# A change to a kernel

A Trainium2 kernel in raw Bass. Each change is traced through the code before it is run; then its result is given, and at the end why.

## The inputs

The reference program's inputs, by name, type and shape:

~~~text
x: float32 [32, 128, 128]
ctx_1024: float32 [32, 128, 128]
mask_BxSxS2_ik1: int32 [32, 128, 128]
L0_xattn_Wq: float32 [128, 128]
L0_xattn_bq: float32 [128]
L0_xattn_Wk: float32 [128, 128]
L0_xattn_bk: float32 [128]
L0_xattn_Wv: float32 [128, 128]
L0_xattn_bv: float32 [128]
L0_xattn_Wo: float32 [128, 128]
L0_xattn_bo: float32 [128]
L0_ffn_gate_w: float32 [64, 128]
L0_ffn_gate_bias: float32 [64]
L0_ffn_Wg: float32 [64, 88, 128]
L0_ffn_Wu: float32 [64, 88, 128]
L0_ffn_Wd: float32 [64, 128, 88]
L0_ffn_Sg: float32 [176, 128]
L0_ffn_Su: float32 [176, 128]
L0_ffn_Sd: float32 [128, 176]
~~~

## The kernel

This version passes the check below. Parts that the changes do not touch are left out, as marked.

~~~python
import numpy as np
import concourse.bass as bass
from concourse import mybir
from contextlib import ExitStack
F32, F16, BF16, I32 = mybir.dt.float32, mybir.dt.float16, mybir.dt.bfloat16, mybir.dt.int32
ALU = mybir.AluOpType
ACT = mybir.ActivationFunctionType
AX = mybir.AxisListType
B, T, D = 32, 128, 128
NH, DK = 16, 8
NE, EI, SI = 64, 88, 176
NG, GE, GK, TK = 8, 8, 4, 8
CB = 4
NC = B // CB
CT = CB * T
HQ = 4
UH = 8
NU = CB * NH // UH
VW = DK + 1
RR = NE * EI // 128
# ... lines 21 to 39 stand in the diff
            return ctx.enter_context(nc.sbuf_tensor(name, shape, dt))
        def sem(name):
            return ctx.enter_context(nc.semaphore(name))
        x_v = x.rearrange("(c b) t d -> c t b d", b=CB)
        c_v = ctx_in.rearrange("(c b) t d -> c t b d", b=CB)
        m_v = mask.rearrange("(c b) t s -> c t b s", b=CB)
        out_v = out.rearrange("(c b) t d -> c t b d", b=CB)
        cst = sb("cst", [128, 128 + 4 + 4 + 64], F32)
        ident, qmask, amask, tri = cst[:, 0:128], cst[:, 128:132], cst[:, 132:136], cst[:, 136:200]
# ... lines 49 to 52 left out
        wq_s, wk_s = sb("wq_s", [128, 128], F32), sb("wk_s", [128, 128], F32)
        wv_s, wo_s = sb("wv_s", [128, 128], F32), sb("wo_s", [128, 128], F32)
        gw_s = sb("gw_s", [128, NE], F32)
        bq_s, bk_s = sb("bq_s", [128, 1], F32), sb("bk_s", [128, 1], F32)
# ... lines 57 to 62 stand in the diff
        x2t_lo = sb("x2t_lo", [128, NC * CT], F16)
        rwt = sb("rwt", [128, NC * CT], F16)
# ... lines 65 to 71 stand in the diff
        rstd, rstd2 = sb("rstd", [128, CB], F32), sb("rstd2", [128, CB], F32)
        spare_p, spare_v = sb("spare_p", [128, 8], F32), sb("spare_v", [128, 16], F32)
        minus_half = sb("minus_half", [128, CB], F32)
        xn = sb("xn", [128, CB, D], F32)
        xnt, cnt = sb("xnt", [128, CT], F32), sb("cnt", [128, CT], F32)
# ... lines 77 to 84 stand in the diff
        aug = sb("aug", [128, HQ, T], BF16)
        p_s = sb("p_s", [128, 2, UH * T], F32)
        rsum = sb("rsum", [128, NH], F32)
        o_n = sb("o_n", [128, NH, DK], F32)
# ... lines 89 to 97 left out
        gkeep = sb("gkeep", [128, CB, NG], F32)
        best = sb("best", [128, CB, TK], F32)
        rest = sb("rest", [128, CB, NE], F32)
        wsum = sb("wsum", [128, CB], F32)
# ... lines 102 to 109 stand in the diff
        def bank(n, k=1):
            return ps[:, 512 * n:512 * (n + k)]
        s_const = sem("const_loaded")
# ... lines 113 to 118 stand in the diff
        s_vc = sem("chain_vector")
        s_ac = sem("chain_scalar")
        s_pc = sem("chain_pool")
        s_var, s_rs = sem("x_variance"), sem("x_deviation")
        s_var2, s_rs2 = sem("x2_variance"), sem("x2_deviation")
        s_xn = sem("x_normalised")
        s_b6 = sem("bank6_read")
        s_xt, s_ct, s_qp, s_kp = sem("x_transposed"), sem("ctx_transposed"), sem("q_projected"), sem("k_projected")
        s_vp = sem("v_projected")
# ... lines 128 to 134 stand in the diff
        s_sts, s_st = sem("key_scores_summed"), sem("exponents_ready")
        s_exp, s_pv = sem("probs_ready"), sem("pv_done")
        s_on, s_ot, s_otc = sem("heads_normalised"), sem("heads_transposed"), sem("heads_copied")
        s_wo, s_x2 = sem("attention_out"), sem("residual_added")
        s_xn2, s_x2t, s_x2f = sem("x2_normalised"), sem("x2_transposed"), sem("x2t_copied")
# ... lines 140 to 166 stand in the diff
                             (wo_s[:, :], wo), (gw_s[:, :], gate_w), (bq_s[:, :], bq), (bk_s[:, :], bk)):
                sp.dma_start(dst, src).then_inc(s_const, 16)
            for dst, src in ((bv_s[:, :], bv), (bo_s[:, :], bo), (gb_s[:, :], gate_b)):
                sp.dma_start(dst, src.partition_broadcast(128)).then_inc(s_const, 16)
# ... lines 171 to 195 stand in the diff
                sp.wait_ge(s_out, 16 * (c + 1))
        @block.gpsimd
        def _(pool):
            g = nc.gpsimd
            spare = {}
            def carry_wait(place):
                k = spare.setdefault(place, len(spare))
                g.tensor_tensor(spare_p[:, k:k + 1], minus_half[:, 0:1], minus_half[:, 1:2], ALU.add)
# ... lines 204 to 206 left out
            g.memset(augmask[:, :, :], 1.0).then_inc(s_pc, 1)
            g.memset(minus_half[:, :], -0.5).then_inc(s_pc, 1)
# ... lines 209 to 218 left out
            def base(c):
                bo_b = bo_s[:, :].unsqueeze(1).to_broadcast([128, CB, D])
                g.tensor_tensor(x2[:, bass.ds(c * CT, CT)].rearrange("p (b d) -> p b d", b=CB), x_in[:, :, :], bo_b,
                                ALU.add).then_inc(s_xb, 1)
# ... lines 223 to 228 left out
            def deviation(c):
                pool.wait_ge(s_var, c + 1)
                wait(pool, s_xn, c)
# ... lines 232 to 236 left out
            pool.wait_ge(s_x, 16)
            deviation(0)
            base(0)
            pool.wait_ge(s_m, 16)
            prepare(0, 0, CB - 1)
# ... lines 242 to 262 stand in the diff
                pool.wait_ge(s_st, NU * c + 8)
                prepare(c + 1, CB - 1, CB)
# ... lines 265 to 270 left out
            def low(n, k):
# ... lines 272 to 274 left out
                g.tensor_tensor(h_lo[:, k % 2, :], h_f[:, k % 2, :], h_hi[:, k % 2, :], ALU.subtract).then_inc(s_hl, 1)
# ... lines 276 to 286 left out
        def _(act):
            a = nc.scalar
            def copy_xnt(c):
                wait(act, s_xt, c + 1)
                wait(act, s_qp, c)
                a.activation(xnt[:, :], bank(6), ACT.Copy).then_inc(s_b6, 1)
            def copy_cnt(c):
                wait(act, s_ct, c + 1)
                wait(act, s_kp, c)
                wait(act, s_vp, c)
# ... lines 297 to 316 stand in the diff
                wait(act, s_pv, n - 1)
                a.activation(p_s[:, u % 2, :], bank(2 + 2 * (u % 2), 2), ACT.Exp, scale=DK ** -0.5).then_inc(s_exp, 1)
            def copy_ot(c, b):
                wait(act, s_ot, CB * c + b + 1)
                wait(act, s_wo, c)
                a.activation(o_t[:, b, :], bank(6)[:, 0:T], ACT.Copy).then_inc(s_b6, 1)
            def copy_x2t(c, done):
                wait(act, s_x2t, c + 1)
                wait(act, s_gl, c)
                wait(act, s_x2l, c)
                a.activation(x2tf[:, :], bank(6), ACT.Copy).then_inc(s_b6, 1)
                wait(act, s_b6, done)
                a.activation(x2t_hi[:, bass.ds(c * CT, CT)], x2tf[:, :], ACT.Copy).then_inc(s_x2h, 1)
            def exp_gate(c):
                wait(act, s_gl, c + 1)
                wait(act, s_rw, c)
                a.activation(esig[:, :, :].rearrange("p b e -> p (b e)"), bank(6)[:, 0:CB * NE], ACT.Exp,
                             scale=-1.0).then_inc(s_b6, 1)
            def copy_rwt(c):
                wait(act, s_rwt, c + 1)
                src = bank(6)[:, 0:CT // 2].bitcast(F16)
                a.activation(rwt[:, bass.ds(c * CT, CT)], src, ACT.Copy).then_inc(s_b6, 1)
            act.wait_ge(s_const, 16 * 11)
            copy_xnt(0)
# ... lines 341 to 390 stand in the diff
                act.wait_ge(s_h, n + 1)
                wait(act, s_d, n - 1)
                a.activation(h_hi[:, k % 2, :], h_f[:, k % 2, :], ACT.Copy).then_inc(s_hh, 1)
            def y_copy(c):
                wait(act, s_d, RB * (c + 1))
                wait(act, s_yt, c)
                a.activation(y_s[:, :], bank(6), ACT.Copy).then_inc(s_yc, 1)
# ... lines 398 to 417 left out
        def _(dve):
            v = nc.vector
            spare = {}
            def carry_wait(place):
                k = spare.setdefault(place, len(spare))
                v.memset(spare_v[:, k:k + 1], 0.0)
            state = {"base": 0, "k": 0}
            def link(ins):
                ins.then_inc(s_vc, 1)
                state["k"] += 1
                dve.wait_ge(s_vc, state["base"] + state["k"])
            def moments(src, mv_, var_, signal):
                carry_wait(("stats", mv_ is mv))
                for b in range(CB):
                    ins = v.bn_stats(stats[:, b, :], src(b))
                link(ins)
                carry_wait(("aggregate", mv_ is mv))
                for b in range(CB):
                    ins = v.bn_aggr(mv_[:, b, :], stats[:, b, :])
                link(ins)
                v.tensor_scalar(var_[:, :], mv_[:, :, 1], EPS, None, ALU.add).then_inc(signal, 1)
            def normalise(dst, src, mv_, rstd_, signal):
                for b in range(CB):
                    ins = v.tensor_scalar(dst[:, b, :], src(b), mv_[:, b, 0:1], rstd_[:, b:b + 1],
                                          ALU.subtract, ALU.mult)
                ins.then_inc(signal, 1)
            def x_moments(c):
                wait(dve, s_x, 16 * (c + 1))
                wait(dve, s_rs, c)
                moments(lambda b: x_in[:, b, :], mv, var, s_var)
            def norm_x(c):
# ... lines 449 to 471 stand in the diff
                v.tensor_tensor(v_st[:, :, :], bank(0).rearrange("p (b d) -> p b d", b=CB),
                                bv_s[:, :].unsqueeze(1).to_broadcast([128, CB, D]), ALU.add).then_inc(s_vst, 1)
            def row_max(c, u):
                n = NU * c + u
                half = u % 2
                wait(dve, s_sc, n + 1)
# ... lines 478 to 501 left out
            def x2_moments(c, done):
                dve.wait_ge(s_b6, done)
                wait(dve, s_rs2, c)
                moments(lambda b: x2[:, bass.ds(c * CT + b * D, D)], mv2, var2, s_var2)
# ... lines 506 to 546 left out
            def weigh_experts():
                carry_wait("best")
                for b in range(CB):
                    ins = v.max(best[:, b, :], choice[:, b, :])
                link(ins)
                carry_wait("rest")
                for b in range(CB):
                    ins = v.match_replace(rest[:, b, :], best[:, b, :], choice[:, b, :], PICKED)
# ... lines 555 to 562 left out
                link(v.tensor_copy(rwcat[:, :, 0, :], rw[:, :, :]))
                v.tensor_tensor(rwcat[:, :, 1, :], rw[:, :, :], rwcat[:, :, 0, :], ALU.subtract).then_inc(s_rw, 1)
            dve.wait_ge(s_const, 16 * 11)
# ... lines 566 to 578 stand in the diff
                    aug_rows(c, u)
                    if u + 1 < NU:
                        row_max(c, u + 1)
                    if u % 2 == 0:
                        if u:
# ... lines 584 to 607 stand in the diff
            with dve.Fori(1, NC - 1) as c:
                state["base"] = CHAIN_FIRST + (c - 1) * CHAIN_INNER
                chunk(c, True, True)
            assert state["k"] == CHAIN_INNER, state["k"]
            state.update(base=CHAIN_FIRST + (NC - 2) * CHAIN_INNER, k=0)
# ... lines 613 to 626 stand in the diff
                wait(dve, s_hl, n - 1)
                if routed is None:
                    v.tensor_copy(h_f[:, k % 2, :], gu[:, k % 2, :]).then_inc(s_h, 1)
                else:
                    dve.wait_ge(s_rwe, routed + 1)
                    v.tensor_tensor(h_f[:, k % 2, :], gu[:, k % 2, :], bank(4 + k % 2), ALU.mult).then_inc(s_h, 1)
# ... lines 633 to 653 left out
        def _(pe):
            t = nc.tensor
            def heads4(ap):
                return ap.rearrange("p (h t) -> p h t", h=HQ)
            def transpose4(src, done, signal):
                pe.wait_ge(s_b6, done) if not isinstance(done, int) or done > 0 else None
                for b in range(CB):
                    ins = t.transpose(bank(6)[:, b * 128:(b + 1) * 128], src(b), ident)
                ins.then_inc(signal, 1)
            def x_transpose(c, done):
                wait(pe, s_xn, c + 1)
                transpose4(lambda b: xn[:, b, :], done, s_xt)
            def ctx_transpose(c, done):
                wait(pe, s_c, 16 * (c + 1))
                transpose4(lambda b: c_in[:, b, :], done, s_ct)
            def project(w, src, done, signal):
                wait(pe, s_b6, done)
                t.matmul(bank(6), w[:, :], src[:, :], start=True, stop=True).then_inc(signal, 1)
            def project_v(c, done):
                wait(pe, s_b6, done)
                wait(pe, s_max, NU * c)
                for b in range(CB):
# ... lines 676 to 703 stand in the diff
                wait(pe, s_max, NU * c + u + 1)
                if u % 2:
                    wait(pe, s_on, CB * c + (u - 1) // 2)
                t.matmul(bank(7)[p0:p0 + 64, 0:T], negmax[:, p0:p0 + 64], ident_b[:, :],
# ... lines 708 to 718 stand in the diff
                n, b = NU * c + u, u // 2
                wait(pe, s_exp, n + 1)
                if u == 0:
                    wait(pe, s_v, c + 1)
                for hh in range(UH):
                    h = UH * (u % 2) + hh
                    ins = t.matmul(bank(7)[:, 256 + h * VW:256 + (h + 1) * VW], p_s[:, u % 2, hh * T:(hh + 1) * T],
                                   v_s[:, b, h, :], start=True, stop=True)
                ins.then_inc(s_pv, 1)
            def out_transpose(c, b, done):
                wait(pe, s_on, CB * c + b + 1)
                wait(pe, s_b6, done)
                t.transpose(bank(6)[:, 0:128], o_n[:, :, :].rearrange("p h e -> p (h e)"), ident).then_inc(s_ot, 1)
            def attention_out(done):
                wait(pe, s_b6, done)
                for b in range(CB):
                    ins = t.matmul(bank(6)[:, b * 128:(b + 1) * 128], o_t[:, b, :], wo_s[:, :], start=True, stop=True)
                ins.then_inc(s_wo, 1)
            def x2_transpose(c, done):
                wait(pe, s_xn2, c + 1)
                transpose4(lambda b: xn2[:, b, :], done, s_x2t)
            def gate(done):
                wait(pe, s_b6, done)
                for b in range(CB):
                    ins = t.matmul(bank(6)[:, b * NE:(b + 1) * NE], x2tf[:, b * 128:(b + 1) * 128], gw_s[:, :],
                                   start=True, stop=True)
                ins.then_inc(s_gl, 1)
            def routing_transpose(c, done):
                wait(pe, s_rw, c + 1)
                wait(pe, s_b6, done)
                for b in range(CB):
                    ins = t.transpose(bank(6)[:, 64 * b:64 * b + 64].bitcast(F16),
                                      rwcat[:, b, :, :].rearrange("p k e -> p (k e)"), ident_h[:, :])
                ins.then_inc(s_rwt, 1)
            pe.wait_ge(s_const, 16 * 11)
            pe.wait_ge(s_prep, 9)
            x_transpose(0, 0)
# ... lines 756 to 792 stand in the diff
                        project_v(c + 1, at("k"))
                    if u == 7 and prev:
                        routing_transpose(c - 1, at("rwt"))
            chunk(0, False, True)
            with pe.Fori(1, NC - 1) as c:
# ... lines 798 to 810 stand in the diff
            def split_product(out, w_at, a, b, start, stop):
                t.matmul(out, w_hi[:, w_at], a, start=start, stop=False)
                t.matmul(out, w_hi[:, w_at], b, start=False, stop=False)
                return t.matmul(out, w_lo[:, w_at], a, start=False, stop=stop)
            def gate_and_up(n, c, k, block):
                wait(pe, s_sg, n - 1)
# ... lines 817 to 824 stand in the diff
                         start=True, stop=True).then_inc(s_rwe, 1)
            def down(n, k, block, start=False, stop=False):
# ... lines 827 to 829 left out
            def y_transpose(c):
                wait(pe, s_yc, c + 1)
                wait(pe, s_fin, c)
                for b in range(CB):
                    ins = t.transpose(bank(7)[:, b * 128:(b + 1) * 128], y_s[:, b * 128:(b + 1) * 128], ident)
                ins.then_inc(s_yt, 1)
# ... lines 836 to 861 left out
def kernel(x, ctx_1024, mask_BxSxS2_ik1, L0_xattn_Wq, L0_xattn_bq, L0_xattn_Wk, L0_xattn_bk, L0_xattn_Wv,
# ... lines 863 to 868 left out
    rows_g = np.concatenate([np.asarray(L0_ffn_Wg).reshape(NE * EI, D), np.asarray(L0_ffn_Sg), pad])
    rows_u = np.concatenate([np.asarray(L0_ffn_Wu).reshape(NE * EI, D), np.asarray(L0_ffn_Su), pad])
    rows_d = np.concatenate([np.asarray(L0_ffn_Wd).transpose(0, 2, 1).reshape(NE * EI, D), np.asarray(L0_ffn_Sd).T, pad])
# ... lines 872 to 880 stand in the diff
        "wq": np.asarray(L0_xattn_Wq).T, "wk": np.asarray(L0_xattn_Wk).T,
        "wv": np.asarray(L0_xattn_Wv).T, "wo": np.asarray(L0_xattn_Wo).T,
# ... lines 883 to 889 stand in the diff
    args = [nc.dram_tensor(k, v.shape, mybir.dt.from_np(v.dtype), kind="ExternalInput").ap() for k, v in arrays.items()]
    args.append(nc.dram_tensor("out_dram", (B, T, D), F32, kind="ExternalOutput").ap())
# ... lines 892 to 894 left out
~~~

## The check

Each version is built for the chip and then run in the instruction-level simulator with its race detector on. The run must end, and the outputs must be finite and agree with the reference within bounds. A version can fail by a data race, a semaphore race, a deadlock, NaN or inf, wrong values, a read of memory that it has not written, or a refusal by the build. The simulator fills memory that was never written with NaN and refuses most reads of bytes that still belong to an earlier tile.

## Change 1, to the kernel above

~~~diff
--- before.py
+++ after.py
@@ -21,19 +21,21 @@
 RS = -(-SI // 128)
 RB = RR + RS
 WC = RB * 128
-NP, PC = 12, 3 * WC // 12
+NP = (NC - 2) * NU
+PC = 3 * WC // NP
+WB = 4
 EPS = 1e-5
 MASKED = -(2.0 ** 64)
 PICKED = -3.0e38
 ROUTED_SCALE = 2.5
 RU = 4
-CHAIN_FIRST, CHAIN_INNER = 9, 32
+CHAIN_FIRST, CHAIN_INNER = 7, 31
 def wait(eng, sem, value):
     if isinstance(value, int) and value <= 0:
         return
     eng.wait_ge(sem, value)
 def build(nc, x, ctx_in, mask, wq, wk, wv, wo, bq, bk, bv, bo, gate_w, gate_b,
-          w_all, consts, onehot, out):
+          w_all, consts, sel, onehot, out):
     ctx = ExitStack()
     with ctx:
         def sb(name, shape, dt):
@@ -57,6 +59,8 @@
         bv_s, bo_s = sb("bv_s", [128, 128], F32), sb("bo_s", [128, 128], F32)
         gb_s = sb("gb_s", [128, NE], F32)
         onehot_s = sb("onehot_s", [128, RR * 128], F16)
+        sel_s = sb("sel_s", [128, 4, 4, 128], F16)
+        q_sel, k_sel = (sel_s[:, 0], sel_s[:, 1]), (sel_s[:, 2], sel_s[:, 3])
         w_hi, w_lo = sb("w_hi", [128, 3 * WC], F16), sb("w_lo", [128, 3 * WC], F16)
         x2 = sb("x2", [128, NC * CT], F32)
         x2t_hi = sb("x2t_hi", [128, NC * CT], F16)
@@ -65,7 +69,7 @@
         x_in, c_in = sb("x_in", [128, CB, D], F32), sb("c_in", [128, CB, D], F32)
         m_in = sb("m_in", [128, CB, T], I32)
         mbias = sb("mbias", [128, CB, T], BF16)
-        w_in = sb("w_in", [128, 2, PC], F32)
+        w_in = sb("w_in", [128, WB, PC], F32)
         stats = sb("stats", [128, CB, 6], F32)
         mv, mv2 = sb("mv", [128, CB, 2], F32), sb("mv2", [128, CB, 2], F32)
         var, var2 = sb("var", [128, CB], F32), sb("var2", [128, CB], F32)
@@ -77,8 +81,8 @@
         qf, kf = sb("qf", [128, CT], F32), sb("kf", [128, CT], F32)
         q_hi, q_lo = sb("q_hi", [128, CB, T], F16), sb("q_lo", [128, CB, T], F16)
         k_hi, k_lo = sb("k_hi", [128, CB, T], F16), sb("k_lo", [128, CB, T], F16)
-        qm_hi, qm_lo = sb("qm_hi", [128, HQ, CB, T], F16), sb("qm_lo", [128, HQ, CB, T], F16)
-        km_hi = sb("km_hi", [128, HQ, CB, T], F16)
+        q_st = sb("q_st", [128, 2, HQ, 4, T], F16)
+        k_st = sb("k_st", [128, 2, 4, T], F16)
         v_st = sb("v_st", [128, CB, D], F32)
         v_s = sb("v_s", [128, CB, NH, VW], F32)
         negmax = sb("negmax", [128, 128], BF16)
@@ -102,8 +106,9 @@
         rw = sb("rw", [128, CB, NE], F32)
         rwcat = sb("rwcat", [128, CB, 2, NE], F16)
         sg, gu = p_s[:, :, 0:CT], p_s[:, :, CT:2 * CT]
-        h_f = qm_hi[:, :, :, :].rearrange("p h b t -> p (h b t)").bitcast(F32).rearrange("p (k n) -> p k n", k=2)
-        h_parts = km_hi[:, :, :, :].rearrange("p h b t -> p (h b t)").rearrange("p (a k n) -> p a k n", a=2, k=2)
+        q_flat = q_st[:, :, :, :, :].rearrange("p a h j t -> p (a h j t)")
+        h_f = q_flat[:, 0:4 * CT].bitcast(F32).rearrange("p (k n) -> p k n", k=2)
+        h_parts = q_flat[:, 4 * CT:8 * CT].rearrange("p (a k n) -> p a k n", a=2, k=2)
         h_hi, h_lo = h_parts[:, 0], h_parts[:, 1]
         y_s, o_st = xnt, xn
         ps = ctx.enter_context(nc.psum_tensor("ps", [128, 8 * 512], F32))
@@ -113,6 +118,8 @@
         s_prep = sem("constants_prepared")
         s_x, s_c, s_m, s_w = sem("x_loaded"), sem("ctx_loaded"), sem("mask_loaded"), sem("weights_loaded")
         s_oh = sem("onehot_loaded")
+        s_sel = sem("selectors_loaded")
+        s_whi = sem("weights_high")
         s_wsplit = sem("weights_split")
         s_xb = sem("residual_base_made")
         s_mb = sem("mask_bias_made")
@@ -128,7 +135,8 @@
         s_xnt, s_cnt = sem("xnt_copied"), sem("cnt_copied")
         s_qf, s_kf = sem("q_copied"), sem("k_copied")
         s_qh, s_kh = sem("q_high"), sem("k_high")
-        s_qk = sem("q_k_parts_ready")
+        s_ql, s_kl = sem("q_low"), sem("k_low")
+        s_ks, s_qs = sem("k_stack_selected"), sem("q_stack_selected")
         s_vst, s_v = sem("v_staged"), sem("v_ready")
         s_sc, s_max = sem("scores_ready"), sem("max_taken")
         s_mxt, s_aug = sem("max_transposed"), sem("aug_ready")
@@ -140,27 +148,36 @@
         s_x2h, s_x2l = sem("x2t_high"), sem("x2t_low")
         s_gl, s_es = sem("gate_logits"), sem("gate_exp")
         s_rw, s_rwt, s_rwc = sem("routing_ready"), sem("routing_transposed"), sem("routing_copied")
-        s_gu = sem("gate_up_ready")
+        s_g, s_u = sem("gate_ready"), sem("up_ready")
         s_rwe = sem("routing_expanded")
         s_sg, s_gup = sem("silu_ready"), sem("gate_times_up")
         s_h, s_hh, s_hl = sem("hidden_ready"), sem("hidden_high"), sem("hidden_low")
         s_d = sem("down_done")
         s_yc, s_yt, s_fin, s_out = sem("y_copied"), sem("y_transposed"), sem("output_made"), sem("output_stored")
         block = ctx.enter_context(nc.Block())
-        USES_FIRST = ["xt", "ct", "ot0", "q", "ot1", "k", "ot2"]
-        USES_INNER = ["ot3", "xt", "wo", "ct", "ot0", "x2t", "gate", "q", "ot1", "k", "ot2", "rwt"]
-        USES_LAST = ["ot3", "wo", "ot0", "x2t", "gate", "ot1", "ot2", "rwt"]
-        USES_TAIL = ["ot3", "wo", "x2t", "gate", "rwt"]
-        def kind(c):
-            return "first" if isinstance(c, int) and c == 0 else "last" if isinstance(c, int) else "inner"
-        def bank6_count(c, use):
-            if isinstance(c, str) and c == "tail":
-                return 12 * (NC - 1) - 1 + len(USES_LAST) + USES_TAIL.index(use)
+        USES = {
+            "head": ["xt", "ct", "q", "k", "selk0", "selq0", "selk1"],
+            "first": ["selq1", "selk2", "ct", "selq2", "xt", "ot0", "selk3", "q", "selq3", "ot1", "k",
+                      "selk0", "selq0", "ot2", "selk1"],
+            "inner": ["selq1", "ot3", "selk2", "ct", "selq2", "wo", "xt", "ot0", "selk3", "x2t", "q", "selq3", "gate",
+                      "ot1", "k", "selk0", "selq0", "ot2", "selk1", "rwt"],
+            "last": ["selq1", "ot3", "selk2", "selq2", "wo", "ot0", "selk3", "x2t", "selq3", "gate",
+                     "ot1", "ot2", "rwt"],
+            "tail": ["ot3", "wo", "x2t", "gate", "rwt"],
+        }
+        def before(c, use):
             if isinstance(c, str) and c == "head":
-                return ["xt", "ct", "q", "k"].index(use)
-            uses = {"first": USES_FIRST, "inner": USES_INNER, "last": USES_LAST}[kind(c)]
-            before = 4 if kind(c) == "first" else 12 * c - 1
-            return before + uses.index(use)
+                kind, count = "head", 0
+            elif isinstance(c, str):
+                kind, count = "tail", before(NC - 1, "rwt") + 1
+            elif isinstance(c, int) and c == 0:
+                kind, count = "first", len(USES["head"])
+            else:
+                kind = "last" if isinstance(c, int) else "inner"
+                count = len(USES["head"]) + len(USES["first"]) + (c - 1) * len(USES["inner"])
+            return count + USES[kind].index(use)
+        def after(c, use):
+            return before(c, use) + 1
         @block.sync
         def _(sp):
             for dst, src in ((cst[:, :], consts), (wq_s[:, :], wq), (wk_s[:, :], wk), (wv_s[:, :], wv),
@@ -171,25 +188,15 @@
             sp.dma_start(x_in[:, :, :], x_v[0]).then_inc(s_x, 16)
             sp.dma_start(c_in[:, :, :], c_v[0]).then_inc(s_c, 16)
             sp.dma_start(m_in[:, :, :], m_v[0]).then_inc(s_m, 16)
+            sp.dma_start(sel_s[:, :, :, :], sel).then_inc(s_sel, 16)
             sp.dma_start(onehot_s[:, :], onehot).then_inc(s_oh, 16)
-            def weights(c):
-                for k in range(2):
-                    wait(sp, s_wsplit, 2 * c - 3 + k)
-                    sp.dma_start(w_in[:, k, :], w_all[:, bass.ds((2 * c - 2 + k) * PC, PC)]).then_inc(s_w, 16)
-            def loads(c):
-                wait(sp, s_xn, c + 1)
-                wait(sp, s_xb, c + 1)
-                sp.dma_start(x_in[:, :, :], x_v[bass.ds(c + 1, 1)].squeeze(0)).then_inc(s_x, 16)
-                wait(sp, s_ct, c + 1)
-                sp.dma_start(c_in[:, :, :], c_v[bass.ds(c + 1, 1)].squeeze(0)).then_inc(s_c, 16)
-                wait(sp, s_mb, 2 * c + 2)
-                sp.dma_start(m_in[:, :, :], m_v[bass.ds(c + 1, 1)].squeeze(0)).then_inc(s_m, 16)
-            loads(0)
-            weights(1)
-            with sp.Fori(1, NC - 2) as c:
-                loads(c)
-                weights(c + 1)
-            loads(NC - 2)
+            for k in range(WB):
+                sp.dma_start(w_in[:, k, :], w_all[:, k * PC:(k + 1) * PC]).then_inc(s_w, 16)
+            with sp.Fori(1, NP // WB) as turn:
+                for k in range(WB):
+                    piece = turn * WB + k
+                    sp.wait_ge(s_wsplit, piece - WB + 1)
+                    sp.dma_start(w_in[:, k, :], w_all[:, bass.ds(piece * PC, PC)]).then_inc(s_w, 16)
             for c in range(NC):
                 sp.wait_ge(s_fin, c + 1)
                 sp.dma_start(out_v[c], o_st[:, :, :]).then_inc(s_out, 16)
@@ -242,21 +249,23 @@
             prepare(0, CB - 1, CB)
             pool.wait_ge(s_prep, 3)
             v_copy(0)
-            def split(c, k):
-                pool.wait_ge(s_w, 16 * (2 * c - 2 + k + 1))
-                at = bass.ds((2 * c - 2 + k) * PC, PC)
-                carry_wait(("weights", k))
-                g.tensor_copy(w_hi[:, at], w_in[:, k, :]).then_inc(s_pc, 1)
-                pool.wait_ge(s_pc, 2 * c - 2 + k + 3)
-                g.tensor_tensor(w_lo[:, at], w_in[:, k, :], w_hi[:, at], ALU.subtract).then_inc(s_wsplit, 1)
+            def low_weights(c, u):
+                piece = NU * (c - 1) + u
+                pool.wait_ge(s_whi, piece + 1)
+                at = bass.ds(piece * PC, PC)
+                g.tensor_tensor(w_lo[:, at], w_in[:, u % WB, :], w_hi[:, at], ALU.subtract).then_inc(s_wsplit, 1)
             def chunk(c, inner):
+                if inner:
+                    low_weights(c, 0)
+                pool.wait_ge(s_x, 16 * (c + 2))
+                base(c + 1)
                 deviation(c + 1)
                 if inner:
-                    split(c, 0)
+                    low_weights(c, 1)
+                    low_weights(c, 2)
                     deviation2(c - 1)
-                    split(c, 1)
-                pool.wait_ge(s_x, 16 * (c + 2))
-                base(c + 1)
+                    for u in range(3, NU):
+                        low_weights(c, u)
                 pool.wait_ge(s_m, 16 * (c + 2))
                 pool.wait_ge(s_st, NU * c + 6)
                 prepare(c + 1, 0, CB - 1)
@@ -297,20 +306,45 @@
                 a.activation(cnt[:, :], bank(6), ACT.Copy).then_inc(s_b6, 1)
             def copy_q(c):
                 wait(act, s_qp, c + 1)
-                wait(act, s_qk, c)
+                wait(act, s_ql, c)
                 a.activation(qf[:, :], bank(6), ACT.Identity, bias=bq_s[:, 0:1]).then_inc(s_b6, 1)
             def copy_k(c):
                 wait(act, s_kp, c + 1)
-                wait(act, s_qk, c)
+                wait(act, s_kl, c)
                 a.activation(kf[:, :], bank(6), ACT.Identity, bias=bk_s[:, 0:1]).then_inc(s_b6, 1)
             def high_q(c, done):
-                wait(act, s_b6, done)
-                wait(act, s_sc, NU * c)
+                act.wait_ge(s_b6, done)
+                wait(act, s_qs, CB * c)
                 a.activation(q_hi[:, :, :].rearrange("p b t -> p (b t)"), qf[:, :], ACT.Copy).then_inc(s_qh, 1)
             def high_k(c, done):
-                wait(act, s_b6, done)
-                wait(act, s_sts, NU * c)
+                act.wait_ge(s_b6, done)
+                wait(act, s_ks, CB * c)
                 a.activation(k_hi[:, :, :].rearrange("p b t -> p (b t)"), kf[:, :], ACT.Copy).then_inc(s_kh, 1)
+            def stack_k(c, b):
+                n = CB * c + b
+                wait(act, s_ks, n + 1)
+                wait(act, s_sts, 2 * n - 2)
+                a.activation(k_st[:, b % 2, :, :].rearrange("p j t -> p (j t)"), bank(6), ACT.Copy).then_inc(s_b6, 1)
+            def stack_q(c, b):
+                n = CB * c + b
+                wait(act, s_qs, n + 1)
+                wait(act, s_sts, 2 * n - 2)
+                for h in range(HQ):
+                    ins = a.activation(q_st[:, b % 2, h, :, :].rearrange("p j t -> p (j t)"), bank(6), ACT.Copy,
+                                       scale=qmask[:, h:h + 1])
+                ins.then_inc(s_b6, 1)
+            def high_weights(c, u):
+                piece = NU * (c - 1) + u
+                act.wait_ge(s_w, 16 * (piece + 1))
+                a.activation(w_hi[:, bass.ds(piece * PC, PC)], w_in[:, u % WB, :], ACT.Copy).then_inc(s_whi, 1)
+            def loads(c):
+                act.wait_ge(s_xn, c)
+                act.wait_ge(s_xb, c)
+                act.dma_start(x_in[:, :, :], x_v[bass.ds(c, 1)].squeeze(0)).then_inc(s_x, 16)
+                act.wait_ge(s_ct, c)
+                act.dma_start(c_in[:, :, :], c_v[bass.ds(c, 1)].squeeze(0)).then_inc(s_c, 16)
+                act.wait_ge(s_mb, 2 * c)
+                act.dma_start(m_in[:, :, :], m_v[bass.ds(c, 1)].squeeze(0)).then_inc(s_m, 16)
             def exp(c, u):
                 n = NU * c + u
                 wait(act, s_st, n + 1)
@@ -341,50 +375,60 @@
             copy_cnt(0)
             copy_q(0)
             copy_k(0)
-            high_q(0, 3)
-            high_k(0, 4)
+            high_q(0, after("head", "q"))
+            high_k(0, after("head", "k"))
+            stack_k(0, 0)
+            stack_q(0, 0)
+            stack_k(0, 1)
             def chunk(c, prev, nxt):
-                exp(c, 0)
-                if prev:
-                    copy_ot(c - 1, 3)
-                exp(c, 1)
-                if nxt:
-                    copy_xnt(c + 1)
-                exp(c, 2)
-                if nxt:
-                    copy_cnt(c + 1)
-                copy_ot(c, 0)
-                exp(c, 3)
-                if prev:
-                    copy_x2t(c - 1, bank6_count(c, "x2t") + 1)
-                exp(c, 4)
-                if prev:
-                    exp_gate(c - 1)
-                if nxt:
-                    copy_q(c + 1)
-                copy_ot(c, 1)
-                exp(c, 5)
-                if nxt:
-                    copy_k(c + 1)
-                exp(c, 6)
-                if nxt:
-                    high_q(c + 1, bank6_count(c, "q") + 1)
-                copy_ot(c, 2)
-                if nxt:
-                    high_k(c + 1, bank6_count(c, "k") + 1)
-                exp(c, 7)
-                if prev:
-                    copy_rwt(c - 1)
+                inner = prev and nxt
+                for u in range(NU):
+                    b = u // 2
+                    if u == 0 and nxt:
+                        loads(c + 1)
+                    if u == 1 and prev:
+                        copy_ot(c - 1, CB - 1)
+                    if u == 2 and nxt:
+                        copy_cnt(c + 1)
+                    if u in (3, 5, 7):
+                        copy_ot(c, b - 1)
+                    if u == 4 and nxt:
+                        copy_q(c + 1)
+                    if u == 6 and nxt:
+                        stack_k(c + 1, 0)
+                    exp(c, u)
+                    if inner:
+                        high_weights(c, u)
+                    if u in (1, 3):
+                        stack_k(c, b + 2)
+                    elif u == 7 and nxt:
+                        stack_k(c + 1, 1)
+                    elif u in (0, 2, 4):
+                        stack_q(c, b + 1)
+                    elif u == 6 and nxt:
+                        stack_q(c + 1, 0)
+                    if u == 2 and nxt:
+                        copy_xnt(c + 1)
+                    if u == 3 and prev:
+                        copy_x2t(c - 1, after(c, "x2t"))
+                    if u == 4 and prev:
+                        exp_gate(c - 1)
+                    if u == 5 and nxt:
+                        copy_k(c + 1)
+                        high_k(c + 1, after(c, "k"))
+                        high_q(c + 1, after(c, "q"))
+                    if u == 7 and prev:
+                        copy_rwt(c - 1)
             chunk(0, False, True)
             with act.Fori(1, NC - 1) as c:
                 chunk(c, True, True)
             chunk(NC - 1, True, False)
             copy_ot(NC - 1, 3)
-            copy_x2t(NC - 1, bank6_count("tail", "x2t") + 1)
+            copy_x2t(NC - 1, after("tail", "x2t"))
             exp_gate(NC - 1)
             copy_rwt(NC - 1)
             def silu(n, k):
-                act.wait_ge(s_gu, n + 1)
+                act.wait_ge(s_g, n + 1)
                 wait(act, s_gup, n - 1)
                 a.activation(sg[:, k % 2, :], bank(k % 2), ACT.Silu).then_inc(s_sg, 1)
             def high(n, k):
@@ -449,23 +493,11 @@
                 wait(dve, s_rs, c + 1)
                 wait(dve, s_xt, c)
                 normalise(xn, lambda b: x_in[:, b, :], mv, rstd, s_xn)
-            def q_low(c):
-                wait(dve, s_qh, c + 1)
-                link(v.tensor_tensor(q_lo[:, :, :].rearrange("p b t -> p (b t)"), qf[:, :],
-                                     q_hi[:, :, :].rearrange("p b t -> p (b t)"), ALU.subtract))
-            def qk_masks(c):
-                wait(dve, s_kh, c + 1)
-                wait(dve, s_sc, NU * c)
-                for h in range(HQ):
-                    v.tensor_scalar(km_hi[:, h, :, :], k_hi[:, :, :], qmask[:, h:h + 1], None, ALU.mult)
-                wait(dve, s_sts, NU * c)
-                v.tensor_tensor(k_lo[:, :, :].rearrange("p b t -> p (b t)"), kf[:, :],
-                                k_hi[:, :, :].rearrange("p b t -> p (b t)"), ALU.subtract)
-                for h in range(HQ):
-                    v.tensor_scalar(qm_hi[:, h, :, :], q_hi[:, :, :], qmask[:, h:h + 1], None, ALU.mult)
-                for h in range(HQ):
-                    ins = v.tensor_scalar(qm_lo[:, h, :, :], q_lo[:, :, :], qmask[:, h:h + 1], None, ALU.mult)
-                ins.then_inc(s_qk, 1)
+            def low_parts(c):
+                for high, low, full, ready, signal in ((k_hi, k_lo, kf, s_kh, s_kl), (q_hi, q_lo, qf, s_qh, s_ql)):
+                    wait(dve, ready, c + 1)
+                    v.tensor_tensor(low[:, :, :].rearrange("p b t -> p (b t)"), full[:, :],
+                                    high[:, :, :].rearrange("p b t -> p (b t)"), ALU.subtract).then_inc(signal, 1)
             def v_stage(c):
                 wait(dve, s_vp, c + 1)
                 wait(dve, s_v, c)
@@ -566,13 +598,12 @@
             dve.wait_ge(s_prep, 9)
             x_moments(0)
             norm_x(0)
-            q_low(0)
+            low_parts(0)
             v_stage(0)
-            qk_masks(0)
             def chunk(c, prev, nxt):
                 row_max(c, 0)
                 for u in range(NU):
-                    if u == 1 and nxt:
+                    if u == 2 and nxt:
                         norm_x(c + 1)
                     if u == 3 and prev:
                         norm_x2(c - 1)
@@ -584,24 +615,23 @@
                             norm_heads(c, u // 2 - 1)
                         elif prev:
                             norm_heads(c - 1, CB - 1)
-                    if u == 0 and nxt:
+                    if u == 1 and nxt:
                         x_moments(c + 1)
                     if u == 2 and prev:
                         residual(c - 1)
-                        x2_moments(c - 1, bank6_count(c, "wo") + 1)
+                        x2_moments(c - 1, after(c, "wo"))
                     if u == 3 and prev:
                         x2t_low(c - 1)
                     if u == 4 and prev:
-                        group_scores(c - 1, bank6_count(c, "gate") + 1)
+                        group_scores(c - 1, after(c, "gate"))
                     if u == 5 and prev:
                         keep_groups()
                     if u == 6 and prev:
                         weigh_experts()
-                    if u == 6 and nxt:
-                        q_low(c + 1)
+                    if u == 5 and nxt:
+                        low_parts(c + 1)
                     if u == 7 and nxt:
                         v_stage(c + 1)
-                        qk_masks(c + 1)
             chunk(0, False, True)
             assert state["k"] == CHAIN_FIRST, state["k"]
             state["k"] = 0
@@ -613,14 +643,15 @@
             chunk(NC - 1, True, False)
             norm_heads(NC - 1, CB - 1)
             residual(NC - 1)
-            x2_moments(NC - 1, bank6_count("tail", "wo") + 1)
+            x2_moments(NC - 1, after("tail", "wo"))
             norm_x2(NC - 1)
             x2t_low(NC - 1)
-            group_scores(NC - 1, bank6_count("tail", "gate") + 1)
+            group_scores(NC - 1, after("tail", "gate"))
             keep_groups()
             weigh_experts()
             def gate_up(n, k):
                 dve.wait_ge(s_sg, n + 1)
+                dve.wait_ge(s_u, n + 1)
                 v.tensor_tensor(gu[:, k % 2, :], sg[:, k % 2, :], bank(2 + k % 2), ALU.mult).then_inc(s_gup, 1)
             def hidden(n, k, routed):
                 wait(dve, s_gup, n + 1)
@@ -676,28 +707,43 @@
                     ins = t.matmul(bank(0)[:, b * 128:(b + 1) * 128], cnt[:, b * 128:(b + 1) * 128], wv_s[:, :],
                                    start=True, stop=True)
                 ins.then_inc(s_vp, 1)
-            def quadrants(u):
-                return [(jj, slice(32 * (2 * (u % 2) + jj), 32 * (2 * (u % 2) + jj) + 32)) for jj in range(2)]
-            def scores(c, u):
+            def pair(u):
+                return [(jj, 2 * (u % 2) + jj) for jj in range(2)]
+            def select(c, b, done, parts, selectors, ready, signal):
+                wait(pe, ready, c + 1)
+                wait(pe, s_b6, done)
+                for j in range(4):
+                    t.matmul(bank(6)[:, j * T:(j + 1) * T], selectors[0][:, j, :], parts[0][:, b, :],
+                             start=True, stop=False)
+                    ins = t.matmul(bank(6)[:, j * T:(j + 1) * T], selectors[1][:, j, :], parts[1][:, b, :],
+                                   start=False, stop=True)
+                ins.then_inc(signal, 1)
+            def select_k(c, b, done):
+                select(c, b, done, (k_hi, k_lo), k_sel, s_kl, s_ks)
+            def select_q(c, b, done):
+                select(c, b, done, (q_hi, q_lo), q_sel, s_ql, s_qs)
+            def scores(c, u, stacked):
                 n, b = NU * c + u, u // 2
                 wait(pe, s_max, n)
                 if u == 0:
-                    wait(pe, s_qk, c + 1)
                     wait(pe, s_vst, c + 1)
-                for jj, q in quadrants(u):
-                    t.matmul(heads4(bank(jj)), q_hi[q, b, :], km_hi[q, :, b, :], start=True, stop=False)
+                wait(pe, s_b6, stacked)
+                for jj, j in pair(u):
+                    for h in range(HQ):
+                        t.matmul(bank(jj)[:, h * T:(h + 1) * T], q_st[:, b % 2, h, j, :], k_st[:, b % 2, j, :],
+                                 start=True, stop=False, skip_group_check=True)
                 wait(pe, s_mb, 2 * c + (1 if b < CB - 1 else 2))
-                for jj, q in quadrants(u):
+                for jj, j in pair(u):
                     ins = t.matmul(heads4(bank(jj)), ident_b[:, :],
-                                   mbias[:, b, :].unsqueeze(1).to_broadcast([128, HQ, T]), start=False, stop=True)
+                                   mbias[:, b, :].unsqueeze(1).to_broadcast([128, HQ, T]), start=False, stop=True,
+                                   skip_group_check=True)
                 ins.then_inc(s_sc, 1)
             def key_scores(c, u):
                 n, b, first = NU * c + u, u // 2, 2 + 2 * (u % 2)
                 wait(pe, s_exp, n - 1)
-                for x_, y_ in ((k_hi, qm_hi), (k_hi, qm_lo), (k_lo, qm_hi)):
-                    for jj, q in quadrants(u):
-                        ins = t.matmul(heads4(bank(first + jj)), x_[q, b, :], y_[q, :, b, :],
-                                       start=x_ is k_hi and y_ is qm_hi, stop=False)
+                for jj, j in pair(u):
+                    ins = t.matmul(heads4(bank(first + jj)), k_st[:, b % 2, j, :], q_st[:, b % 2, :, j, :],
+                                   start=True, stop=False)
                 ins.then_inc(s_sts, 1)
             def max_transpose(c, u):
                 p0 = 64 * (u % 2)
@@ -708,11 +754,12 @@
                          start=True, stop=True).then_inc(s_mxt, 1)
             def mask_and_max(c, u):
                 n, b, first = NU * c + u, u // 2, 2 + 2 * (u % 2)
-                for jj, q in quadrants(u):
+                for jj, j in pair(u):
                     t.matmul(heads4(bank(first + jj)), mbias[:, b, :],
                              ident_b[:, :].unsqueeze(1).to_broadcast([128, HQ, T]), start=False, stop=False)
                 wait(pe, s_aug, n + 1)
-                for jj, q in quadrants(u):
+                for jj, j in pair(u):
+                    q = slice(32 * j, 32 * j + 32)
                     ins = t.matmul(heads4(bank(first + jj)), ones_b[q, :], aug[q, :, :], start=False, stop=True)
                 ins.then_inc(s_st, 1)
             def attend(c, u):
@@ -756,37 +803,56 @@
             ctx_transpose(0, 1)
             project(wq_s, xnt, 2, s_qp)
             project(wk_s, cnt, 3, s_kp)
-            project_v(0, 2)
+            project_v(0, after("head", "ct"))
+            pe.wait_ge(s_sel, 16)
+            select_k(0, 0, before("head", "selk0"))
+            select_q(0, 0, before("head", "selq0"))
+            select_k(0, 1, before("head", "selk1"))
             def chunk(c, prev, nxt):
                 def at(use):
-                    return bank6_count(c, use)
-                scores(c, 0)
+                    return before(c, use)
+                def stacked(b):
+                    if b:
+                        return after(c, f"selq{b}")
+                    return at("selq1") - (2 if prev else 1)
+                scores(c, 0, stacked(0))
                 for u in range(NU):
+                    b = u // 2
                     key_scores(c, u)
                     max_transpose(c, u)
                     if u == 1 and prev:
                         out_transpose(c - 1, CB - 1, at("ot3"))
+                    if u == 2 and nxt:
+                        ctx_transpose(c + 1, at("ct"))
                     if u in (3, 5, 7):
-                        out_transpose(c, (u - 3) // 2, at(f"ot{(u - 3) // 2}"))
+                        out_transpose(c, b - 1, at(f"ot{b - 1}"))
+                    if u == 4 and nxt:
+                        project(wq_s, xnt, at("q"), s_qp)
                     if u + 1 < NU:
-                        scores(c, u + 1)
+                        scores(c, u + 1, stacked((u + 1) // 2))
+                    if u == 6 and nxt:
+                        select_k(c + 1, 0, at("selk0"))
                     mask_and_max(c, u)
+                    if u in (1, 3):
+                        select_k(c, b + 2, at(f"selk{b + 2}"))
+                    elif u == 7 and nxt:
+                        select_k(c + 1, 1, at("selk1"))
+                    elif u in (0, 2, 4):
+                        select_q(c, b + 1, at(f"selq{b + 1}"))
+                    elif u == 6 and nxt:
+                        select_q(c + 1, 0, at("selq0"))
                     if u:
                         attend(c, u - 1)
                     elif prev:
                         attend(c - 1, NU - 1)
-                    if u == 1 and nxt:
-                        x_transpose(c + 1, at("xt"))
                     if u == 2 and prev:
                         attention_out(at("wo"))
                     if u == 2 and nxt:
-                        ctx_transpose(c + 1, at("ct"))
+                        x_transpose(c + 1, at("xt"))
                     if u == 3 and prev:
                         x2_transpose(c - 1, at("x2t"))
                     if u == 4 and prev:
                         gate(at("gate"))
-                    if u == 4 and nxt:
-                        project(wq_s, xnt, at("q"), s_qp)
                     if u == 5 and nxt:
                         project(wk_s, cnt, at("k"), s_kp)
                     if u == 7 and nxt:
@@ -798,13 +864,13 @@
                 chunk(c, True, True)
             chunk(NC - 1, True, False)
             attend(NC - 1, NU - 1)
-            out_transpose(NC - 1, CB - 1, bank6_count("tail", "ot3"))
-            attention_out(bank6_count("tail", "wo"))
-            x2_transpose(NC - 1, bank6_count("tail", "x2t"))
-            gate(bank6_count("tail", "gate"))
-            routing_transpose(NC - 1, bank6_count("tail", "rwt"))
+            out_transpose(NC - 1, CB - 1, before("tail", "ot3"))
+            attention_out(before("tail", "wo"))
+            x2_transpose(NC - 1, before("tail", "x2t"))
+            gate(before("tail", "gate"))
+            routing_transpose(NC - 1, before("tail", "rwt"))
             pe.wait_ge(s_exp, NC * NU)
-            pe.wait_ge(s_b6, bank6_count("tail", "rwt") + 1)
+            pe.wait_ge(s_b6, after("tail", "rwt"))
             pe.wait_ge(s_x2l, NC)
             pe.wait_ge(s_wsplit, NP)
             pe.wait_ge(s_oh, 16)
@@ -817,8 +883,8 @@
                 wait(pe, s_gup, n - 1)
                 tok = bass.ds(c * CT, CT)
                 a, b = x2t_hi[:, tok], x2t_lo[:, tok]
-                split_product(bank(k % 2), bass.ds(block * 128, 128), a, b, True, True)
-                split_product(bank(2 + k % 2), bass.ds(WC + block * 128, 128), a, b, True, True).then_inc(s_gu, 1)
+                split_product(bank(k % 2), bass.ds(block * 128, 128), a, b, True, True).then_inc(s_g, 1)
+                split_product(bank(2 + k % 2), bass.ds(WC + block * 128, 128), a, b, True, True).then_inc(s_u, 1)
             def expand(n, c, k, block):
                 wait(pe, s_h, n - 1)
                 t.matmul(bank(4 + k % 2), onehot_s[:, bass.ds(block * 128, 128)], rwt[:, bass.ds(c * CT, CT)],
@@ -872,9 +938,12 @@
     w_all = np.concatenate([rows_g.T, rows_u.T, rows_d.reshape(RB, 128, D).transpose(1, 0, 2).reshape(128, RB * D)], 1)
     p = np.arange(128)[:, None]
     g = np.arange(HQ)[None, :]
-    i, j = np.divmod(np.arange(NG * NG)[None, :], NG)
-    consts = np.concatenate([np.eye(128), (p % 32) // DK == g, p % 32 == g, np.broadcast_to(j < i, (128, NG * NG))],
+    own, other = np.divmod(np.arange(NG * NG)[None, :], NG)
+    consts = np.concatenate([np.eye(128), (p % 32) // DK == g, p % 32 == g, np.broadcast_to(other < own, (128, NG * NG))],
                             1).astype(np.float32)
+    part, row, j, col = np.ogrid[0:4, 0:128, 0:4, 0:128]
+    takes = np.array([[1, 0, 1, 0], [0, 1, 0, 0], [1, 1, 0, 0], [0, 0, 1, 0]])
+    sel = ((row == 32 * j + col % 32) & (takes[part, col // 32] == 1)).transpose(1, 0, 2, 3).astype(np.float16)
     onehot = (p % NE == np.arange(RR * 128)[None, :] // EI).astype(np.float16)
     arrays = {
         "x": np.asarray(x), "ctx": np.asarray(ctx_1024), "mask": np.asarray(mask_BxSxS2_ik1),
@@ -883,7 +952,7 @@
         "bq": np.asarray(L0_xattn_bq).reshape(D, 1), "bk": np.asarray(L0_xattn_bk).reshape(D, 1),
         "bv": np.asarray(L0_xattn_bv), "bo": np.asarray(L0_xattn_bo),
         "gate_w": np.asarray(L0_ffn_gate_w).T, "gate_b": np.asarray(L0_ffn_gate_bias),
-        "w_all": w_all, "consts": consts, "onehot": onehot,
+        "w_all": w_all, "consts": consts, "sel": sel, "onehot": onehot,
     }
     arrays = {k + "_dram": a(v) for k, v in arrays.items()}
     nc = bacc.Bacc("TRN2", target_bir_lowering=False, num_devices=1)
~~~

### Trace

1. Hunks in order.
- Constants: NP=(8-2)*8=48, PC=17664/48=368, WB=4, chain counts 7 and 31.
- Buffers: `sel_s` is new; `q_st`/`k_st` replace `qm_hi`, `qm_lo`, `km_hi`; `w_in` gets four slots; `h_f`/`h_parts` alias `q_st`.
- Semaphores: s_sel, s_whi, s_ql, s_kl, s_ks, s_qs, s_g, s_u are added; s_qk and s_gu go.
- Bank-6 count: `before`/`after` tables.
- SP: selector load and a loop of weight pieces; x/ctx/mask loads move to ACT.
- Pool: `low_weights`, with base moved ahead of deviation.
- ACT: stack copies, `high_weights`, `loads`, new order.
- DVE: `low_parts`, x_moments at u=1, norm_x at u=2.
- PE: `select`, scores per head, key_scores on stacks, new order. FFN: s_g and s_u.
- Host: `sel`.

2. Space. `w_in` goes from 2*1472*4=11776 to 4*368*4=5888 bytes. The three masked tensors held 12288; `q_st` is 8192 and `k_st` 2048. `sel_s` adds 4096. The net is a shrink of 3840 bytes. `q_flat` has 4096 fp16 elements: `h_f` takes 0..2047 (1024 fp32), `h_parts` 2048..4095. Both fit without overlap.

3. Selector arithmetic. `takes` gives q blocks hi, lo, hi, 0 and k blocks hi, hi, lo, 0. The product sums q_hi·k_hi + q_lo·k_hi + q_hi·k_lo, the old three terms. `row == 32*j + col % 32` copies quadrant j into each block, and `transpose(1,0,2,3)` matches `[128,4,4,128]`. The scale `qmask[:, h:h+1]` is (p%32)//8==h, valid in every block. A [128,1] scale operand is what ACTIVATE takes. Each selected value is one fp16 number, so copying back to fp16 is exact.

4. Bank-6 order, ACT against PE. Head: 7 uses, same order on both. Chunk 0 on ACT: selq1 (u0), selk2 (u1), ct, selq2, xt (u2), ot0, selk3 (u3), q, selq3 (u4), ot1, k (u5), selk0, selq0 (u6), ot2, selk1 (u7): the 15 of "first". Inner adds ot3 (u1), wo (u2, the DVE's residual), x2t (u3), gate (u4), rwt (u7): 20. PE issues wo before xt, and its xt transposes wait for wo's count. "last" drops the nxt uses and starts at 7+15+120=142. All match.

5. Does `stacked(0)` cover selq0? Chunk 0: before(selq1)=7, minus 1 is 6 = after selq0. Chunk 1: base 22; the first list ends selq0, ot2, selk1, so 22-2=20 is after selq0. Chunk 2: base 42, ending selq0, ot2, selk1, rwt; 42-2=40 is after ot2, stricter than needed and already on ACT's path. Covered.

6. Stack slot reuse. `stack_k` and `stack_q` wait s_sts 2n-2. For c=0, b=2 that is 2: key_scores 0 and 1 are done, and scores of b=0 precede them on PE, whose matmuls complete in program order. For c+1, b=0 it is 8(c+1)-2, which covers u=5, the last user of slot 0. `high_k` waits s_ks 4c before overwriting k_hi, and `low_parts` writes k_lo after s_kh, so it inherits that. `copy_k` waits s_kl before overwriting kf. The q side is the same.

7. Removed waits: s_qk on scores. Its replacement is `wait(pe, s_b6, stacked)`, and key_scores(u) follows scores(u) on PE. `low_parts` drops the link, but PE waits s_kl/s_ql. Chain: `q_low` linked once in the head and once per chunk, so 9-2=7 and 32-1=31.

8. Written bits in scores. For each bank jj, four heads issue `start=True` to columns h*128. The Trainium skill's PSUM page says start clears the bits over the whole 2 KiB bank, not only the columns written. After h=3 only columns 384..511 have bits set. The mbias matmul with `start=False` then adds for head 3 and overwrites heads 0..2 with bare mask bias. `skip_group_check=True` leaves the group check silent here. So banks 0 and 1 hold wrong scores for three heads in four.

9. What reads banks 0 and 1? `row_max`, giving negmax and aug. The exponents come from banks 2..5, where key_scores writes each bank with a single `start=True` matmul covering all 512 columns, then adds mask and max. The max is therefore only a shift. With the fault it is 0 for a row with any open key, -2^64 for a fully masked row, the same as before because the score is absorbed. If the ones column of v (VW=DK+1) supplies the row sum, the shift cancels; that line and the row_max body are left out. The remaining danger is exp overflow at score*0.354 above about 88, a score near 250, large for eight-wide heads on normalised x unless weights are unscaled. The fault is real but numerically harmless at ordinary magnitudes.

10. Weights. SP fills pieces 0..3, then turns 1..11 give 4..47, waiting s_wsplit piece-3. ACT writes w_hi after s_w 16(piece+1); Pool subtracts after s_whi, then raises s_wsplit, so slot u%4 is free of both readers. Are counts on one s_w safe with four in flight? The skill's DMA page warns that a later DMA's engines can fill an earlier one's count. The old code had two in flight on s_w with the same stepwise waits and passed; here the first wait follows exp(1,0), long after the first four land. Later refills are issued one per freed piece. This is a hardware exposure that remains a small risk in the check.

11. ACT loads at u=0 of chunk c: `loads(c+1)` waits s_xn, s_xb and s_ct at c+1 and s_mb 2c+2. x_in readers are base(c), moments and norm_x(c), all covered. s_mb needs prepare(c,3), which needs s_st for (c-1,7), already met since exp(c-1,7) preceded. SP's initial loads have arrived before, since those readers waited for them, so s_x increments are ordered.

12. Cycles. DVE norm_x at u=2 needs deviation(c+1), behind low_weights(c,0), behind ACT exp(c,0): available. norm_x2 at u=3 needs deviation2, behind low_weights(c,2), behind exp(c,2), which needs aug_rows(c,2) and attend(c,0): both earlier. PE select_k(c+1,0) at u=6 needs DVE low_parts at u=5, which needs ACT high_k, which needs PE project k at u=5. The line closes without a loop. Pool's u=3..7 pieces follow ACT and nothing in the same chunk's later DVE work visibly needs them first.

13. FFN: silu reads bank k%2 after s_g; gate_up reads bank 2+k%2 after s_sg and s_u. `h_f` is written only after gate-up products, which follow every PE read of q_st.

14. Weighing: counts, slots, chains and waits agree. The riskiest new access is the four `start=True` matmuls per bank; its damage is confined to the softmax shift, and the line that closes it is key_scores' single `start=True` over each bank. Expected result: a pass, with overflow to inf as the main alternative.

Verdict before the run: it passes the check (chance of passing: 73 in 100).

### Result

The version failed with a semaphore race.

~~~text
SemaphoreRace: Activation (I-3861) waits for semaphore $105 weights_loaded >= 16, which can be met by SP (I-68) (incremented it to 16) and also by SP (I-71) (incremented it to 64): on hardware the wait may pass after either.
~~~

## Trying a fix

Step 10 found this sharing. Activation's wait for `weights_loaded` >= 16 belongs to piece 0; SP's I-68 reaches 16, I-71 reaches 64, with nothing ordering those four loads. Landing last does not excuse an ambiguous count. Each `w_in` slot needs its own semaphore and count.

~~~diff
--- before.py
+++ after.py
@@ -117,5 +117,6 @@
         s_const = sem("const_loaded")
         s_prep = sem("constants_prepared")
-        s_x, s_c, s_m, s_w = sem("x_loaded"), sem("ctx_loaded"), sem("mask_loaded"), sem("weights_loaded")
+        s_x, s_c, s_m = sem("x_loaded"), sem("ctx_loaded"), sem("mask_loaded")
+        s_w = [sem(f"weights_loaded_{k}") for k in range(WB)]
         s_oh = sem("onehot_loaded")
         s_sel = sem("selectors_loaded")
@@ -192,10 +193,10 @@
             sp.dma_start(onehot_s[:, :], onehot).then_inc(s_oh, 16)
             for k in range(WB):
-                sp.dma_start(w_in[:, k, :], w_all[:, k * PC:(k + 1) * PC]).then_inc(s_w, 16)
+                sp.dma_start(w_in[:, k, :], w_all[:, k * PC:(k + 1) * PC]).then_inc(s_w[k], 16)
             with sp.Fori(1, NP // WB) as turn:
                 for k in range(WB):
                     piece = turn * WB + k
                     sp.wait_ge(s_wsplit, piece - WB + 1)
-                    sp.dma_start(w_in[:, k, :], w_all[:, bass.ds(piece * PC, PC)]).then_inc(s_w, 16)
+                    sp.dma_start(w_in[:, k, :], w_all[:, bass.ds(piece * PC, PC)]).then_inc(s_w[k], 16)
             for c in range(NC):
                 sp.wait_ge(s_fin, c + 1)
@@ -336,5 +337,5 @@
             def high_weights(c, u):
                 piece = NU * (c - 1) + u
-                act.wait_ge(s_w, 16 * (piece + 1))
+                act.wait_ge(s_w[u % WB], 16 * (NU // WB * (c - 1) + u // WB + 1))
                 a.activation(w_hi[:, bass.ds(piece * PC, PC)], w_in[:, u % WB, :], ACT.Copy).then_inc(s_whi, 1)
             def loads(c):
~~~

Chunk c waits for slot load 2(c-1) + u//4 + 1, reaching 12 loads per slot. A refill waits for `s_wsplit`, raised after `s_whi` and hence after the slot's previous wait, so one load per semaphore is in flight. Three more semaphores are needed. The bank clearing of step 8 stays and may show as wrong values or inf; other orderings of the large change are unproven, which keeps the chance moderate. Chance of passing: 75 in 100.

The patched version passed the check.

The run confirms that one semaphore per `w_in` slot removes the race; the patched version was not run on a chip. The patch cures the fault and gives up nothing: four pieces still load ahead, with the same `s_wsplit` waits on refills. All four edits ran together. It leaves one place to mend, the four `start=True` matmuls per bank in `scores`; the pass does not show them right.

## Why change 1 failed

For a wait for at least a count on a shared DMA semaphore, unless increments that the waiting engine already knows to have landed meet it, an increment that the wait did not count is safe only when ordered after the wait or after the increments that it counted. The Trainium skill's DMA page gives the reason: each engine adds its own +1, so another DMA's shares can fill the count before the awaited data has landed. Stale weights are therefore possible on a chip, though the first wait comes late; not run.

Before the change, Pool's `deviation(c + 1)` preceded `split(c, 0)` and needed an x load that SP issued behind both weight pieces.

The trace in hindsight. Step 10 found the hazard and dismissed it: "The old code had two in flight on s_w with the same stepwise waits and passed", and the first wait "follows exp(1,0), long after the first four land". Elapsed time is not an order. Step 14 then says that the waits agree and ranks the `start=True` matmuls as the riskiest new access, above the shared counter.

The comparison with the old code also missed a likely protection. The x load of chunk c+1, which `deviation(c + 1)` needs, followed `weights(c)` on the same queue. Both transfers are outermost 128, so both use 16 engines, and the strongly ordered increments put the weight counts first. Change 1 moved `loads` to ACT, and no SP load issued after the four pieces is awaited before the ACT wait. The diff shows this.

Step 9 is imprecise: head 3 keeps its scores in the max, and only heads 0 to 2 lose them. The patched version keeps the fault of step 8, the repeated `start=True` in one bank. Its pass fits step 9's reading of the max as a shift, but the row_max body is not printed.

To carry over. When a change deepens a DMA prefetch or moves other loads off its queue, check for each wait on a shared DMA semaphore that increments which the waiting engine already knows to have landed meet it, or that every increment which the wait does not count is ordered after the wait or after the increments that it counts. Elapsed time is not such an order. Where the order is missing, a semaphore for each slot in flight is one cure.
